# A change to a kernel

A Trainium2 kernel in raw Bass. Each change is traced through the code before it is run; then its result is given, and at the end why.

## The inputs

From the reference program:

~~~python
kernel_name = 'mk_gnn_resnorm_d1_gnn_r64_0eac73'
_drawn_inputs = setup_inputs
def setup_inputs(seed: int=0):
    np.random.seed(seed)
    _w = jnp.asarray
    def _rec_inputs():
        import jax
        import jax.numpy as jnp
        _gk = jax.random.key(seed)
        x = -0.000202 + 1 * jax.random.normal(jax.random.fold_in(_gk, 1), (100000, 128), jnp.float32)
        src = jax.random.randint(jax.random.fold_in(_gk, 2), (50000,), 0, 100000, jnp.int32)
        dst = jnp.minimum((100000 * jax.random.uniform(jax.random.fold_in(_gk, 3), (50000,)) ** 2.0).astype(jnp.int32), 99999)
        _o = jnp.argsort(dst, stable=True)
        src = src[_o]
        dst = dst[_o]
        return (x, src, dst)
    x, src, dst = _rec_inputs()
    def _L0_gnn_setup():
        import jax, jax.numpy as jnp
        import numpy as np
        N_NODES = 50000
        N_EDGES = 12500
        IN_CH = 128
        OUT_CH = 128
        key = jax.random.key(seed)
        k1, k2, k3, k4 = jax.random.split(key, 4)
        x = jax.random.normal(k1, (N_NODES, IN_CH), dtype=jnp.float32)
        edge_index = jax.random.randint(k2, (2, N_EDGES), 0, N_NODES, dtype=jnp.int64)
        W = jax.random.normal(k3, (OUT_CH, IN_CH), dtype=jnp.float32) / np.sqrt(IN_CH)
        b = jax.random.normal(k4, (OUT_CH,), dtype=jnp.float32) * 0.01
        agg_weight = jnp.ones((1,), dtype=jnp.float32)
        return {'x': x, 'edge_index': edge_index, 'W': W, 'b': b, 'agg_weight': agg_weight}
    _L0_gnn_all = _L0_gnn_setup()
    _L0_gnn_in = {k: v for k, v in _L0_gnn_all.items() if k in ('W', 'b', 'agg_weight')}
    del _L0_gnn_all
    return {'x': x, 'src': src, 'dst': dst, 'L0_gnn_W': _L0_gnn_in['W'], 'L0_gnn_b': _L0_gnn_in['b'], 'L0_gnn_agg_weight': _L0_gnn_in['agg_weight']}
def setup_inputs(seed=0):
    import zlib
    import numpy as np
    out = dict(_drawn_inputs(seed))
    spreads = {}
    factors = {'L0_gnn_b': 8.0}
    for name, (base, spread) in spreads.items():
        noise = np.random.default_rng([zlib.crc32(name.encode()), seed]).standard_normal(out[name].shape)
        drawn = base * np.exp(spread * noise) if base else spread * noise
        out[name] = jnp.asarray(drawn.astype(out[name].dtype))
    for name, factor in factors.items():
        out[name] = (out[name] * factor).astype(out[name].dtype)
    return out
~~~

## The kernel

This version passes the check below. Parts that the changes do not touch are left out, as marked.

~~~python
import concourse.bass as bass
from concourse import mybir
from contextlib import ExitStack
def gnn_resnorm_kernel(nc, x, src, dst, W, b, agg_weight, hi_scratch, out, most=128):
    f32, i32 = mybir.dt.float32, mybir.dt.int32
    bf16, f16 = mybir.dt.bfloat16, mybir.dt.float16
    ALU, ACT, AX = mybir.AluOpType, mybir.ActivationFunctionType, mybir.AxisListType.X
    P = 128
    N, D = x.shape
    E = src.shape[0]
    GN = 4 * P
    G = N // GN
    PL = (N - G * GN) // 4
    GA = G + 1
    NP = GA // 2
    NB = 5 * NP
    TAIL = 64
    FIRST = [-(-2 * GN * k // 5) for k in range(6)]
    WIN = [(FIRST[k] - TAIL) % GN for k in range(5)]
    WIDTH = [FIRST[k + 1] - FIRST[k] + TAIL for k in range(5)]
    SW = max(WIDTH) + max(WIDTH) % 2
    TAIL_FROM = 2 * GN - 5 * TAIL
    LO = 16
    LO_BITS = 4
    HI = 64
    NS = HI * LO // 2
    C = -(-E // P)
    BC = 16
    B = -(-C // BC)
    CA = B * BC
    KB = 4
    PAD = 1 << 17
    FULL = 1 << 30
    RING = 8
    R = 4
    RX = 8
    EPS = 1e-5
    assert NS >= NB and 1 << LO_BITS == LO and CA <= KB * P and GA % R == 0 and GN == 512 and NB <= 512 and N <= 1 << 17
    ctx = ExitStack()
    with ctx:
        def sb(name, shape, dt=f32):
            return ctx.enter_context(nc.sbuf_tensor(name, shape, dt))
        def sem(name):
            return ctx.enter_context(nc.semaphore(name))
        def at_least(eng, s, count):
            if not isinstance(count, int) or count > 0:
                eng.wait_ge(s, count)
        ones = sb("ones", [P, P])
        ident = sb("ident", [P, P])
# ... lines 50 to 56 left out
        part = sb("part", [P, 1])
# ... lines 58 to 61 left out
        b_bc = sb("b_bc", [P, D])
        aw = sb("aw", [P, 1])
        b_res = sb("b_res", [3, D])
        b_parts = sb("b_parts", [3, 3, D], bf16)
        b_acc = sb("b_acc", [3, D])
        b3 = sb("b3", [P, D], bf16)
# ... lines 68 to 82 left out
        w1_col = sb("w1_col", [P, KB * P])
        ratio_col = sb("ratio_col", [P, KB * P])
        w2_col = sb("w2_col", [P, KB * P])
# ... lines 86 to 97 left out
        most_hi = sb("most_hi", [HI, 1])
        most_all = sb("most_all", [1, 1])
        over = sb("over", [1, 1], i32)
# ... lines 101 to 107 left out
        tab1, tab2 = turned[:, 0:NB], turned[:, NB:2 * NB]
        emp, low4 = (turned[:, i * NB:(i + 1) * NB].bitcast(i32) for i in (2, 3))
        tabi = sb("tabi", [P, NB], i32)
        tabq = sb("tabq", [P, NB], i32)
        table = sb("table", [P, NB, 2], i32)
        now = sb("now", [P, RX // 2, 5, 2], i32)
        xg = sb("xg", [P, RX // 2, 5, D])
        with ExitStack() as sorting:
            def sort_sb(name, shape, dt):
                return sorting.enter_context(nc.sbuf_tensor(name, shape, dt))
            oh_lo = sort_sb("oh_lo", [P, B, BC, LO], bf16)
            oh_hi = sort_sb("oh_hi", [P, B, BC, HI], bf16)
            hi_row = sort_sb("hi_row", [P, 2, BC * P], bf16)
            oh_hiT = sort_sb("oh_hiT", [P, 2, BC * P], bf16)
# ... lines 122 to 138 left out
        baw = sb("baw", [P, D])
# ... lines 140 to 152 left out
        bank = [ctx.enter_context(nc.psum_tensor(f"bank{i}", [P, 512], f32)) for i in range(8)]
        TABLES = bank[0:2]
        PREFIX = bank[2:4]
        SORT = bank[4:6]
        SAME = bank[6:8]
        AGG, OUT, DEG = bank[0:2], bank[2:4] + bank[6:8], bank[4:6]
# ... lines 159 to 168 left out
        s_cvt = sem("s_cvt")
# ... lines 170 to 173 left out
        s_excess = sem("s_excess")
        s_excess_row = sem("s_excess_row")
        s_spill = sem("s_spill")
        s_spilled = sem("s_spilled")
        s_origin = sem("s_origin")
        s_zero = sem("s_zero")
        s_mx = sem("s_mx")
        s_mxT = sem("s_mxT")
        s_over = sem("s_over")
        s_hrow = [sem(f"s_hrow{i}") for i in range(2)]
        s_hiT = sem("s_hiT")
        s_prefix = sem("s_prefix")
        s_bnow = sem("s_bnow")
        s_same = sem("s_same")
        s_samec = sem("s_samec")
        s_q = sem("s_q")
        s_own = sem("s_own")
        s_place_at = sem("s_place_at")
        s_beyond = sem("s_beyond")
        s_slot = sem("s_slot")
        s_oh = sem("s_oh")
        s_oh2 = sem("s_oh2")
        s_place = sem("s_place")
        s_clean = sem("s_clean")
        s_dec = sem("s_dec")
        s_idx = sem("s_idx")
        s_g0 = [sem(f"s_g0_{i}") for i in range(RX // 2)]
        s_g12 = [sem(f"s_g12_{i}") for i in range(RX // 2)]
        s_g34 = [sem(f"s_g34_{i}") for i in range(RX // 2)]
        s_x = [sem(f"s_x{i}") for i in range(R)]
        s_st = [sem(f"s_st{i}") for i in range(R)]
        s_sel = sem("s_sel")
        s_agg = sem("s_agg")
        s_aggc = sem("s_aggc")
        s_out = sem("s_out")
        s_h = sem("s_h")
        s_stats = sem("s_stats")
        s_mv = sem("s_mv")
        s_std = sem("s_std")
        s_rstd = sem("s_rstd")
        s_y = sem("s_y")
        z_seed = sem("z_seed")
        z_init = sem("z_init")
        z_xg = sem("z_xg")
        z_hg = sem("z_hg")
        z_pT = sem("z_pT")
        z_xgT = sem("z_xgT")
        z_msg_ps = sem("z_msg_ps")
        z_eq = sem("z_eq")
        z_msg = sem("z_msg")
        z_comb = sem("z_comb")
        z_hnew = sem("z_hnew")
        z_now = sem("z_now")
# ... lines 227 to 234 left out
        def lagging(first, second):
            for k in range(B):
                first(k, k % 2, lambda lo, hi, k=k: second(k - 1, 1 - k % 2, lo, hi) if k else None)
            second(B - 1, (B - 1) % 2, 0, C - (B - 1) * BC)
        def rounds(eng, stages):
            def step(stage, many, v):
                g = many * (SPAN * R) + v
                pair = many * (SPAN * R // 2) + v // 2
                turns = many * SPAN + v // R
                pair_turns = many * (SPAN * R // RX) + v // RX
                stage(g, v % R, turns, pair, v % RX // 2, pair_turns)
            def static(i):
                for stage, lag in stages:
                    if 0 <= i - lag < GA:
                        step(stage, 0, i - lag)
# ... lines 250 to 257 left out
        SPAN = 4
# ... lines 259 to 261 left out
        def _(sp):
# ... lines 263 to 273 left out
            sp.dma_start(w_sb[:], W).then_inc(s_w, 16)
            sp.dma_start(b_bc[:], b.rearrange("(o d) -> o d", o=1).broadcast_to([P, D])).then_inc(s_w, 16)
            sp.dma_start(aw[:], agg_weight.rearrange("(o d) -> o d", o=1).broadcast_to([P, 1])).then_inc(s_w, 16)
            sp.wait_ge(s_rows, 1)
            sp.dma_start(hi_scratch.rearrange("(k r p) -> r k p", r=P, p=P), hi_rows[:]).then_inc(s_scratch, 16)
            sp.wait_ge(s_scratch, 16)
            def load_rows(k):
                at_least(sp, s_hiT, k - 1)
                sp.dma_start(hi_row[:, k % 2], hi_scratch[k * (BC * P):(k + 1) * (BC * P)].rearrange(
                    "(o n) -> o n", o=1).broadcast_to([P, BC * P])).then_inc(s_hrow[k % 2], 16)
            load_rows(0)
            load_rows(1)
            sp.wait_ge(s_excess, 1)
            sp.dma_start(excess_row[:].rearrange("o (h c) -> o h c", h=HI), excess[:]).then_inc(s_excess_row, 16)
            sp.wait_ge(s_spill, 2)
            sp.dma_start(spilled[:], spill_row[:, 0:NS].rearrange("o (h c) -> o h c", h=HI)).then_inc(s_spilled, 16)
            for k in range(2, B):
                load_rows(k)
            sp.wait_ge(s_over, 1)
            flag = sp.value_load(over[0:1, 0:1], min_val=0, max_val=1)
            with sp.If(flag):
# ... lines 295 to 298 left out
                def pass_group(g, rows, p):
                    sp.wait_ge(z_store, g * 16 + 16)
                    sp.dma_start(h[0:p, 0], rows).then_inc(z_h, 16)
                    sp.wait_ge(z_norm, g + 1)
                    sp.dma_start(rows, h[0:p, 0]).then_inc(z_store, 16)
# ... lines 304 to 307 left out
            with sp.Else():
                sp.wait_ge(s_place, C)
                def load(g, u, n, pair, m, mn):
                    at_least(sp, s_h, g - R + 1)
                    if isinstance(g, int) and g == G:
                        sp.dma_start(xt[0:PL, u], x[G * GN:N, :].rearrange("(p j) d -> p j d", j=4)).then_inc(s_x[u], 16)
                    else:
                        sp.dma_start(xt[:, u], x[bass.ds(g * GN, GN), :].rearrange("(p j) d -> p j d", j=4)
                                     ).then_inc(s_x[u], 16)
                def store(g, u, n, pair, m, mn):
                    sp.wait_ge(s_y, 4 * g + 4)
                    if isinstance(g, int) and g == G:
                        sp.dma_start(out[G * GN:N, :].rearrange("(p j) d -> p j d", j=4), y[0:PL, u]).then_inc(s_st[u], 16)
                    else:
                        sp.dma_start(out[bass.ds(g * GN, GN), :].rearrange("(p j) d -> p j d", j=4), y[:, u]
                                     ).then_inc(s_st[u], 16)
# ... lines 324 to 327 left out
        def _(pool):
# ... lines 329 to 350 left out
            nc.gpsimd.memset(before_now[:], 0.0).then_inc(s_const, 1)
            nc.gpsimd.memset(b3[:], 0.0).then_inc(s_const, 1)
            pool.wait_ge(s_const, 13)
            pool.wait_ge(s_cvt, 6)
            nc.gpsimd.tensor_copy(src_idx[:], src_col[:]).then_inc(z_init, 1)
            nc.gpsimd.tensor_copy(dst_idx[:], dst_col[:]).then_inc(z_init, 1)
            nc.gpsimd.memset(xg[:], 0.0).then_inc(s_clean, 1)
            pool.wait_ge(s_over, 1)
            flag = pool.value_load(over[0:1, 0:1], min_val=0, max_val=1)
            last_node = pool.to_reg(N - 1)
            with pool.If(flag):
                pool.wait_ge(s_place, C)
                nc.gpsimd.memset(xg1[:], 0.0).then_inc(z_init, 1)
                nc.gpsimd.memset(hg[:], 0.0).then_inc(z_init, 1)
# ... lines 365 to 382 left out
            with pool.Else():
                pool.wait_ge(s_clean, 1)
                def gather(g, u, n, pair, m, mn):
                    if u % 2 == 0:
                        pool.wait_ge(s_idx, pair + 1)
                        pool.nop(nofuse=True)
                    for k, landed in ((0, s_g0), (1, s_g12), (2, s_g12)) if u % 2 == 0 else ((3, s_g34), (4, s_g34)):
                        nc.gpsimd.indirect_dma_start(
                            out=xg[:, m, k], out_offset=None, in_=x,
                            in_offset=bass.IndirectOffsetOnAxis(ap=now[:, m, k, 0:1], axis=0)).then_inc(landed[m], 16)
                rounds(pool, [(gather, 0)])
        @block.tensor
        def _(pe):
            pe.wait_ge(s_const, 4)
            pe.wait_ge(s_w, 48)
            nc.tensor.transpose(bank[7][:, 0:P], w_sb[:], ident[:]).then_inc(s_cols, 1)
            def turn_rows(to, rows):
                for k in range(KB):
                    last = nc.tensor.transpose(to[:, k * P:(k + 1) * P], rows[:, k, :], ident[:])
                last.then_inc(s_cols, 1)
# ... lines 403 to 409 left out
                                            start=(k == 0 and i == 0), stop=(k == B - 1 and i == BC - 1),
                                            skip_group_check=True)
            last.then_inc(s_hist, 1)
            pe.wait_ge(s_rows, 7)
            turn_rows(bank[0], turn[:, 0])
            turn_rows(bank[3], word1[:].bitcast(f32))
            turn_rows(bank[2], word2[:].bitcast(f32))
            turn_rows(bank[6], turn[:, 3])
            turn_rows(bank[1], turn[:, 4])
            pe.wait_ge(s_mx, 1)
            nc.tensor.transpose(SORT[1][0:1, 0:HI], most_hi[:], ident[0:HI, 0:HI]).then_inc(s_mxT, 1)
            pe.wait_ge(s_zero, 1)
            pe.wait_ge(s_cvt, 6)
            def count(k, q, place_some):
                hot = lambda i: oh_hiT[:, q, i * P:(i + 1) * P]
                def prefix():
                    at_least(pe, s_bnow, k - 1)
                    for i in range(BC):
                        left = BC - i
                        nc.tensor.matmul(PREFIX[q][0:HI, (i + 1) * LO:(BC + 1) * LO].rearrange("h (c l) -> h c l", l=LO),
                                         oh_hi[:, k, i], oh_lo[:, k, i].unsqueeze(1).broadcast_to([P, left, LO]),
                                         start=(i == 0), stop=False, skip_group_check=True)
                    if k:
                        pe.wait_ge(s_bnow, k)
                        carried = before_now[:, 1 - q, BC * LO:(BC + 1) * LO]
                    else:
                        pe.wait_ge(s_origin, 2)
                        carried = origin[:]
                    nc.tensor.matmul(PREFIX[q][0:HI, 0:(BC + 1) * LO].rearrange("h (c l) -> h c l", l=LO),
                                     ident_bf[:, 0:HI], carried.unsqueeze(1).broadcast_to([P, BC + 1, LO]),
                                     start=False, stop=True, skip_group_check=True).then_inc(s_prefix, 1)
                def same(c):
                    at_least(pe, s_samec, k * 4 + (c - 1))
                    nc.tensor.matmul(SAME[c % 2][:], ident_bf[:], not_earlier[:].rearrange("p c e -> p (c e)"),
                                     start=True, stop=False, skip_group_check=True)
                    for j in range(4):
                        last = nc.tensor.matmul(SAME[c % 2][:, j * P:(j + 1) * P], hot(4 * c + j), hot(4 * c + j),
                                                start=False, stop=True, skip_group_check=True)
                    last.then_inc(s_same, 1)
                def add(c):
                    pe.wait_ge(s_samec, k * 4 + (c + 1))
                    for j in range(4):
                        i = 4 * c + j
                        ranks = SORT[q][:, i * LO:(i + 1) * LO]
                        nc.tensor.matmul(ranks, hot(i), before_now[:, q, i * LO:(i + 1) * LO], start=True, stop=False,
                                         skip_group_check=True)
                        last = nc.tensor.matmul(ranks, same_hi[:, c % 2, j], oh_lo[:, k, i], start=False, stop=True,
                                                skip_group_check=True)
                    return last
                prefix()
                pe.wait_ge(s_hiT, k + 1)
                same(0)
                same(1)
                place_some(0, 4)
                pe.wait_ge(s_bnow, k + 1)
                at_least(pe, s_own, k - 1)
                add(0)
                same(2)
                add(1)
                same(3)
                place_some(4, 8)
                add(2)
                add(3).then_inc(s_q, 1)
                place_some(8, BC)
            def place(k, q, lo, hi):
                for i in range(lo, hi):
                    pe.wait_ge(s_oh, k * (2 * BC) + (2 * i + 2))
                    pe.wait_ge(s_oh2, k * BC + (i + 1))
                    for w, hot in ((0, oh_s1[:, i % RING]), (1, oh_s2[:, i % RING])):
                        last = nc.tensor.matmul(TABLES[w][:, 0:NB], hot, oh_t[:, i % RING], start=(k == 0 and i == 0),
                                                stop=False, skip_group_check=True)
                    last.then_inc(s_place, 1)
            lagging(count, place)
            pe.wait_ge(s_over, 1)
            flag = pe.value_load(over[0:1, 0:1], min_val=0, max_val=1)
            with pe.If(flag):
                pe.wait_ge(s_dec, 2)
                with pe.Fori(0, C) as c:
                    pe.wait_ge(z_xg, 16 * c + 16)
                    nc.tensor.transpose(pT, xg1[:], ident[:]).then_inc(z_pT, 1)
                    pe.wait_ge(z_xgT, 2 * c + 2)
                    nc.tensor.matmul(pR, ones[:], diag[:], start=True, stop=True)
                    nc.tensor.matmul(pM, xgT[:], wT[:], start=True, stop=True).then_inc(z_msg_ps, 1)
                    pe.wait_ge(z_msg, c + 1)
                    pe.wait_ge(z_eq, c + 1)
                    nc.tensor.matmul(pC, eq[:], msg[:], start=True, stop=True).then_inc(z_comb, 1)
            with pe.Else():
                pe.wait_ge(s_dec, 2)
                def aggregate(g, u, n, pair, m, mn):
                    last_group = isinstance(g, int) and g == GA - 1
                    h, q = u // 2, u % 2
                    if q == 0:
                        parts = [(m, h, 0, TAIL, WIDTH[0]), (m, h, 1, 0, WIDTH[1]), (m, h, 2, 0, GN - WIN[2])]
                        pe.wait_ge(s_g0[m], 16 * mn + 16)
                        pe.wait_ge(s_g12[m], 32 * mn + 32)
                        pe.wait_ge(s_sel, 5 * pair + 3)
                    else:
                        parts = [(m, h, 2, GN - WIN[2], WIDTH[2]), (m, h, 3, 0, WIDTH[3]), (m, h, 4, 0, WIDTH[4])]
                        pe.wait_ge(s_g34[m], 32 * mn + 32)
                        if last_group:
                            pe.wait_ge(s_sel, 5 * pair + 5)
                        else:
                            m1 = (m + 1) % (RX // 2)
                            parts.append((m1, 1 - h, 0, 0, TAIL))
                            pe.wait_ge(s_g0[m1], 16 * mn + (32 if m1 == 0 else 16))
                            pe.wait_ge(s_sel, 5 * pair + 6)
                    at_least(pe, s_aggc, 2 * g - 2)
                    for of_deg in (False, True):
                        for i, (ring, half, k, lo, hi) in enumerate(parts):
                            at = (WIN[k] + lo) % GN
                            if of_deg:
                                last = nc.tensor.matmul(DEG[q][:, at:at + hi - lo], ones_deg[:], selh[:, half, k, lo:hi],
                                                        start=(i == 0), stop=(i == len(parts) - 1), skip_group_check=True)
                            else:
                                nc.tensor.matmul(AGG[q][:, at:at + hi - lo], xg[:, ring, k], sel[:, half, k, lo:hi],
                                                 start=(i == 0), stop=(i == len(parts) - 1), skip_group_check=True)
                    last.then_inc(s_agg, 1)
                def project(g, u, n, pair, m, mn):
                    pe.wait_ge(s_aggc, 2 * g + 2)
                    at_least(pe, s_h, g - 3)
                    q = u % 2
                    for j in range(4):
                        nodes = slice(j * P, (j + 1) * P)
                        nc.tensor.matmul(OUT[u][:, nodes], aggT[:, q, nodes], wT[:], start=(j == 0), stop=False,
                                         skip_group_check=True)
                        last = nc.tensor.matmul(OUT[u][:, nodes], deg[:, q, nodes], b3[:], start=False, stop=True,
                                                skip_group_check=True)
                    last.then_inc(s_out, 1)
                rounds(pe, [(aggregate, 0), (project, 1)])
        @block.vector
        def _(dve):
            step_no = [0]
            def after(ins):
                step_no[0] += 1
                ins.then_inc(s_bp, 1)
                dve.wait_ge(s_bp, step_no[0])
            V = nc.vector
            LSR, LSL, AND, OR, XOR = (ALU.logical_shift_right, ALU.logical_shift_left, ALU.bitwise_and,
# ... lines 548 to 572 left out
            for k in range(B):
# ... lines 574 to 576 left out
                V.tensor_tensor(oh_hi[:, k], hi_col[:, cols].unsqueeze(2).broadcast_to([P, BC, HI]),
                                iota_hi[:].unsqueeze(1).broadcast_to([P, BC, HI]), ALU.is_equal).then_inc(s_ohk, 1)
            dve.wait_ge(s_dst, 48)
            V.tensor_scalar(e2[:], dst_rows[:], 4, 16, LSR, LSL)
            after(V.tensor_scalar(e0[:], pos[:], 16, None, LSL))
            V.tensor_scalar(word1[:], e2[:], FULL, None, OR)
            V.tensor_scalar(e1[:], dst_rows[:], 15, 25, AND, LSL)
            after(V.tensor_scalar(e0[:], e0[:], FULL, None, OR))
            V.tensor_tensor(word2[:], e0[:], e1[:], OR).then_inc(s_rows, 1)
            V.tensor_copy(turn[:, 3], src_rows[:]).then_inc(s_rows, 1)
            V.tensor_copy(turn[:, 4], dst_rows[:]).then_inc(s_rows, 1)
            V.tensor_copy(ident_bf[:], ident[:])
            V.tensor_scalar(not_earlier[:], later[:].unsqueeze(1).broadcast_to([P, 4, P]), -1.0, None, ALU.add
                            ).then_inc(s_zero, 1)
            V.memset(spill_row[:, 0:1], 0.0).then_inc(s_spill, 1)
            dve.wait_ge(s_cvt, 6)
            after(V.reciprocal(ratio_col[:], w1_col[:]))
            V.tensor_tensor(ratio_col[:], w2_col[:], ratio_col[:], ALU.mult).then_inc(s_zero, 1)
            dve.wait_ge(s_hist, 1)
            after(V.tensor_copy(counts[:], SORT[0][0:HI, 0:LO]))
            heads, tails = (counts[:].rearrange("h (c two) -> h c two", two=2)[:, :, i] for i in range(2))
            V.scalar_tensor_tensor(excess[:], heads, -float(P), tails, ALU.add, ALU.add).then_inc(s_excess, 1)
            dve.wait_ge(s_excess_row, 16)
            V.tensor_tensor_scan(spill_row[:, 1:NS + 1], excess_row[:], zero_row[:], 0.0, ALU.add, ALU.max
                                 ).then_inc(s_spill, 1)
            dve.wait_ge(s_spilled, 16)
            origins = origin[0:HI].rearrange("h (c two) -> h c two", two=2)
            V.tensor_copy(origins[:, :, 0], spilled[:]).then_inc(s_origin, 1)
            V.tensor_tensor(origins[:, :, 1], spilled[:], heads, ALU.add).then_inc(s_origin, 1)
            after(V.tensor_tensor(head_end[:], spilled[:], heads, ALU.add))
            V.tensor_reduce(most_hi[:], head_end[:], AX, ALU.max).then_inc(s_mx, 1)
            def rank(k, q, hots_some):
                dve.wait_ge(s_hrow[q], 16 * (k // 2) + 16)
                at_least(dve, s_q, k - 1)
                V.tensor_scalar(oh_hiT[:, q], hi_row[:, q], part[:], None, ALU.is_equal).then_inc(s_hiT, 1)
                hots_some(0, BC)
                dve.wait_ge(s_q, k + 1)
                V.tensor_tensor(own[:], SORT[q][:, 0:BC * LO].rearrange("p (c l) -> p c l", l=LO),
                                oh_lo[:, k], ALU.mult).then_inc(s_own, 1)
                dve.wait_ge(s_own, k + 1)
                V.tensor_reduce(place_at[:], own[:], AX, ALU.add).then_inc(s_place_at, 1)
                dve.wait_ge(s_place_at, k + 1)
                V.tensor_scalar(beyond[:], place_at[:], float(P), None, ALU.is_ge).then_inc(s_beyond, 1)
                dve.wait_ge(s_beyond, k + 1)
                V.scalar_tensor_tensor(slot[:, q], beyond[:], -float(P), place_at[:], ALU.mult, ALU.add).then_inc(s_slot, 1)
                V.tensor_tensor(t_now[:, q], beyond[:], t_col[:, k * BC:(k + 1) * BC], ALU.add).then_inc(s_slot, 1)
            def spread(k, q, lo, hi):
                dve.wait_ge(s_slot, 2 * k + 2)
                for i in range(lo, hi):
                    at_least(dve, s_place, k * BC + (i - RING + 1))
                    V.tensor_scalar(oh_s1[:, i % RING], iota_nb[:, 0:P], slot[:, q, i:i + 1],
                                    w1_col[:, k * BC + i:k * BC + i + 1], ALU.is_equal, ALU.mult).then_inc(s_oh, 1)
                    V.tensor_scalar(oh_t[:, i % RING], iota_nb[:], t_now[:, q, i:i + 1], None, ALU.is_equal).then_inc(s_oh, 1)
            dve.wait_ge(s_mxT, 1)
            after(V.tensor_reduce(most_all[:], SORT[1][0:1, 0:HI], AX, ALU.max))
            V.tensor_scalar(over[:], most_all[:], float(most), None, ALU.is_gt).then_inc(s_over, 1)
            lagging(rank, spread)
            after(V.tensor_copy(b_parts[:, 0], b_bc[0:3]))
            after(V.tensor_tensor(b_res[:], b_bc[0:3], b_parts[:, 0], ALU.subtract))
            after(V.tensor_copy(b_parts[:, 1], b_res[:]))
            after(V.tensor_tensor(b_acc[:], b_res[:], b_parts[:, 1], ALU.subtract))
            after(V.tensor_copy(b_parts[:, 2], b_acc[:]))
            after(V.tensor_scalar(b_acc[:], b_parts[:, 0], ident[0:3, 0:1], None, ALU.mult))
            after(V.scalar_tensor_tensor(b_res[:], b_parts[:, 1], ident[0:3, 1:2], b_acc[:], ALU.mult, ALU.add))
            after(V.scalar_tensor_tensor(b3[0:3], b_parts[:, 2], ident[0:3, 2:3], b_res[:], ALU.mult, ALU.add))
            dve.wait_ge(s_place, C)
            V.tensor_copy(tab1, TABLES[0][:, 0:NB]).then_inc(s_dec, 1)
            V.tensor_copy(tab2, TABLES[1][:, 0:NB]).then_inc(s_dec, 1)
            dve.wait_ge(s_dec, 2)
            i1, i2 = tab1.bitcast(i32), tab2.bitcast(i32)
            V.tensor_scalar(emp, i1, FULL, FULL, XOR, AND)
            V.tensor_scalar(low4, i2, 15 << 25, 25, AND, LSR)
            after(V.tensor_scalar(tabi[:], i1, 8191 << 16, 12, AND, LSR))
            after(V.tensor_tensor(low4, low4, tabi[:], OR))
            after(V.tensor_scalar(tabi[:], emp, 30, None, LSR))
            after(V.scalar_tensor_tensor(table[:, :, 0], tabi[:], part[:], low4, ALU.mult, ALU.add))
            after(V.tensor_scalar(emp, emp, 20, None, LSR))
            after(V.tensor_scalar(tabq[:], i2, (GN - 1) << 16, 16, AND, LSR))
            after(V.tensor_tensor(table[:, :, 1], tabq[:], emp, OR))
            flag = dve.value_load(over[0:1, 0:1], min_val=0, max_val=1)
            with dve.If(flag):
                dve.wait_ge(z_init, 4)
                after(V.tensor_scalar(baw[:], b_bc[:], aw[:], None, ALU.mult))
                with dve.Fori(0, C) as c:
                    mine = src_col[:, bass.ds(c, 1)]
                    V.tensor_copy(now_dst[:], dst_idx[:, bass.ds(c, 1)]).then_inc(z_now, 1)
                    V.tensor_copy(now_src[:], src_idx[:, bass.ds(c, 1)]).then_inc(z_now, 1)
                    dve.wait_ge(z_pT, c + 1)
                    V.tensor_copy(xgT[:], pT).then_inc(z_xgT, 1)
                    V.tensor_scalar(diag[:], ident[:], mine, None, ALU.mult).then_inc(z_xgT, 1)
                    dve.wait_ge(z_msg_ps, c + 1)
                    V.scalar_tensor_tensor(msg[:], pM, aw[:], baw[:], ALU.mult, ALU.add).then_inc(z_msg, 1)
                    V.tensor_scalar(eq[:], pR, mine, None, ALU.is_equal).then_inc(z_eq, 1)
                    dve.wait_ge(z_eq, c + 1)
                    V.scalar_tensor_tensor(junk[:], eq[:], 1.0, earlier[:], ALU.mult, ALU.mult,
                                           accum_out=cnt[:]).then_inc(z_cnt, 1)
                    dve.wait_ge(z_cnt, 3 * c + 1)
                    V.tensor_scalar(skip[:], cnt[:], 1.0, float(1 << 20), ALU.min, ALU.mult).then_inc(z_cnt, 1)
                    dve.wait_ge(z_cnt, 3 * c + 2)
                    V.tensor_tensor(widx[:], skip[:], mine, ALU.add).then_inc(z_cnt, 1)
                    dve.wait_ge(z_comb, c + 1)
                    dve.wait_ge(z_hg, 16 * c + 16)
                    dve.wait_ge(z_cnt, 3 * c + 3)
                    V.tensor_tensor(msg[:], pC, hg[:], ALU.add).then_inc(z_hnew, 1)
                def layernorm(p, g):
                    dve.wait_ge(z_h, 16 * g + 16)
                    hh, qq = h[0:p, 0], xt[0:p, 0]
                    V.tensor_reduce(st[0:p, 0, :], hh, AX, ALU.add).then_inc(z_var, 1)
                    dve.wait_ge(z_var, 5 * g + 1)
                    V.tensor_scalar(st[0:p, 1, :], st[0:p, 0, :], 1.0 / D, None, ALU.mult).then_inc(z_var, 1)
                    dve.wait_ge(z_var, 5 * g + 2)
                    V.tensor_tensor(hh, hh, st[0:p, 1, :].unsqueeze(2).broadcast_to([p, 4, D]), ALU.subtract
                                    ).then_inc(z_var, 1)
                    dve.wait_ge(z_var, 5 * g + 3)
                    V.tensor_tensor(qq, hh, hh, ALU.mult).then_inc(z_sq, 1)
                    dve.wait_ge(z_sq, g + 1)
                    V.tensor_reduce(st[0:p, 2, :], qq, AX, ALU.add).then_inc(z_var, 1)
                    dve.wait_ge(z_var, 5 * g + 4)
                    V.tensor_scalar(st[0:p, 0, :], st[0:p, 2, :], 1.0 / D, EPS, ALU.mult, ALU.add).then_inc(z_var, 1)
                    dve.wait_ge(z_std, 2 * g + 1)
                    V.reciprocal(st[0:p, 2, :], st[0:p, 3, :]).then_inc(z_std, 1)
                    dve.wait_ge(z_std, 2 * g + 2)
                    V.tensor_tensor(hh, hh, st[0:p, 2, :].unsqueeze(2).broadcast_to([p, 4, D]), ALU.mult
                                    ).then_inc(z_norm, 1)
                with dve.Fori(0, G) as g:
                    layernorm(P, g)
                layernorm(PL, G)
            with dve.Else():
                def fetch(g, u, n, pair, m, mn):
                    if u % 2 == 0:
                        at_least(dve, s_agg, g - (RX - 2))
                        V.tensor_copy(now[:, m].rearrange("p k w -> p (k w)"),
                                      table[:, bass.ds(pair * 5, 5)].rearrange("p k w -> p (k w)")).then_inc(s_idx, 1)
                def select(g, u, n, pair, m, mn):
                    if u % 2 == 0:
                        dve.wait_ge(s_idx, pair + 1)
                        at_least(dve, s_agg, g - (R - 2))
                    for k in (0, 1, 2) if u % 2 == 0 else (3, 4):
                        V.tensor_scalar(sel[:, u // 2, k, 0:WIDTH[k]], iota_win[:, WIN[k]:WIN[k] + WIDTH[k]],
                                        now[:, m, k, 1:2], None, ALU.is_equal).then_inc(s_sel, 1)
                def add_x(g, u, n, pair, m, mn):
                    dve.wait_ge(s_out, g + 1)
                    dve.wait_ge(s_x[u], 16 * n + 16)
                    at_least(dve, s_y, 4 * g - 4 * R + 4)
                    V.scalar_tensor_tensor(h[:, u].rearrange("p j d -> p (j d)"), OUT[u][:], aw[:],
                                           xt[:, u].rearrange("p j d -> p (j d)"), ALU.mult, ALU.add).then_inc(s_h, 1)
                def moments(g, u, n, pair, m, mn):
                    dve.wait_ge(s_h, g + 1)
                    for j in range(4):
                        V.bn_stats(stats[:, u, j], h[:, u, j]).then_inc(s_stats, 1)
                def combine(g, u, n, pair, m, mn):
                    dve.wait_ge(s_stats, 4 * g + 4)
                    dve.nop(nofuse=True)
                    for j in range(4):
                        V.bn_aggr(mv[:, u, j], stats[:, u, j]).then_inc(s_mv, 1)
                def invert(g, u, n, pair, m, mn):
                    dve.wait_ge(s_std, g + 1)
                    V.reciprocal(rstd[:, u], std[:, u]).then_inc(s_rstd, 1)
                def recentre(g, u, n, pair, m, mn):
                    dve.wait_ge(s_rstd, 2 * g + 1)
                    V.scalar_tensor_tensor(shift[:, u], mv[:, u, :, 0], -1.0, rstd[:, u], ALU.mult, ALU.mult
                                           ).then_inc(s_rstd, 1)
# ... lines 739 to 741 left out
        def _(act):
            act.wait_ge(s_cols, 1)
            nc.scalar.copy(wT[:], bank[7][:, 0:P]).then_inc(s_cvt, 1)
            for turned_back, (column, turned) in enumerate(((t_col, bank[0]), (w1_col, bank[3]), (w2_col, bank[2]),
                                                            (src_col, bank[6]), (dst_col, bank[1]))):
                act.wait_ge(s_cols, 4 + turned_back)
                nc.scalar.copy(column[:], turned[:]).then_inc(s_cvt, 1)
            def clip(k, q, scale_some):
                act.wait_ge(s_prefix, k + 1)
                at_least(act, s_q, k - 1)
                nc.scalar.copy(before_now[0:HI, q], PREFIX[q][0:HI, 0:(BC + 1) * LO]).then_inc(s_bnow, 1)
                def same(c):
                    act.wait_ge(s_same, k * 4 + (c + 1))
                    nc.scalar.activation(same_hi[:, c % 2].rearrange("p j e -> p (j e)"), SAME[c % 2][:], ACT.Relu
                                         ).then_inc(s_samec, 1)
                scale_some(0, 4)
                same(0)
                same(1)
                scale_some(4, 8)
                same(2)
                same(3)
                scale_some(8, BC)
            def second_word(k, q, lo, hi):
                for i in range(lo, hi):
                    act.wait_ge(s_oh, k * (2 * BC) + (2 * i + 1))
                    at_least(act, s_place, k * BC + (i - RING + 1))
                    nc.scalar.activation(oh_s2[:, i % RING], oh_s1[:, i % RING], ACT.Copy, scale=ratio_col[:, k * BC + i:k * BC + i + 1]
                                         ).then_inc(s_oh2, 1)
            act.wait_ge(s_zero, 2)
            lagging(clip, second_word)
            act.wait_ge(s_over, 1)
            flag = act.value_load(over[0:1, 0:1], min_val=0, max_val=1)
            with act.If(flag):
                def root(p, g):
                    act.wait_ge(z_var, 5 * g + 5)
                    nc.scalar.activation(st[0:p, 3, :], st[0:p, 0, :], ACT.Sqrt).then_inc(z_std, 1)
                with act.Fori(0, G) as g:
                    root(P, g)
                root(PL, G)
            with act.Else():
                def keep_sums(g, u, n, pair, m, mn):
                    act.wait_ge(s_agg, g + 1)
                    at_least(act, s_out, g - 1)
                    nc.scalar.copy(aggT[:, u % 2], AGG[u % 2][:]).then_inc(s_aggc, 1)
                    nc.scalar.copy(deg[:, u % 2], DEG[u % 2][:]).then_inc(s_aggc, 1)
                def spread_of(g, u, n, pair, m, mn):
                    act.wait_ge(s_mv, 4 * g + 4)
                    nc.scalar.activation(std[:, u], mv[:, u, :, 1], ACT.Sqrt, bias=eps[:]).then_inc(s_std, 1)
                def normalise(g, u, n, pair, m, mn):
                    act.wait_ge(s_rstd, 2 * g + 2)
                    at_least(act, s_st[u], 16 * n)
                    for j in range(4):
                        nc.scalar.activation(y[:, u, j], h[:, u, j], ACT.Identity, bias=shift[:, u, j:j + 1],
                                             scale=rstd[:, u, j:j + 1]).then_inc(s_y, 1)
                rounds(act, [(keep_sums, 0), (spread_of, 2), (normalise, 3)])
_INS = ['x', 'src', 'dst', 'L0_gnn_W', 'L0_gnn_b', 'L0_gnn_agg_weight']
def kernel(**inputs):
# ... lines 799 to 804 left out
    for name in _INS:
        a = _np.ascontiguousarray(inputs[name])
        arrays[f"in_{name}"] = a
        args.append(nc.dram_tensor(f"in_{name}", a.shape, _mybir.dt.from_np(a.dtype), kind="ExternalInput").ap())
    slots = 4 * 128 * 128
    args.append(nc.dram_tensor("hi_scratch", (slots,), _mybir.dt.bfloat16, kind="Internal").ap())
    args.append(nc.dram_tensor("out_0", inputs['x'].shape, _mybir.dt.float32, kind="ExternalOutput").ap())
# ... lines 812 to 815 left out
~~~

## The check

Each version is built for the chip and then run in the instruction-level simulator with its race detector on. The run must end, and the outputs must be finite and agree with the reference within bounds. A version can fail by a data race, a semaphore race, a deadlock, NaN or inf, wrong values, a read of memory that it has not written, or a refusal by the build. The simulator fills memory that was never written with NaN and refuses most reads of bytes that still belong to an earlier tile.

## Change 1, to the kernel above

~~~diff
--- before.py
+++ after.py
@@ -180,6 +180,9 @@
         s_mx = sem("s_mx")
         s_mxT = sem("s_mxT")
         s_over = sem("s_over")
+        s_ratio = sem("s_ratio")
+        s_dec1 = sem("s_dec1")
+        s_dec2 = sem("s_dec2")
         s_hrow = [sem(f"s_hrow{i}") for i in range(2)]
         s_hiT = sem("s_hiT")
         s_prefix = sem("s_prefix")
@@ -195,7 +198,6 @@
         s_oh2 = sem("s_oh2")
         s_place = sem("s_place")
         s_clean = sem("s_clean")
-        s_dec = sem("s_dec")
         s_idx = sem("s_idx")
         s_g0 = [sem(f"s_g0_{i}") for i in range(RX // 2)]
         s_g12 = [sem(f"s_g12_{i}") for i in range(RX // 2)]
@@ -214,6 +216,7 @@
         s_y = sem("s_y")
         z_seed = sem("z_seed")
         z_init = sem("z_init")
+        z_baw = sem("z_baw")
         z_xg = sem("z_xg")
         z_hg = sem("z_hg")
         z_pT = sem("z_pT")
@@ -416,8 +419,6 @@
             turn_rows(bank[2], word2[:].bitcast(f32))
             turn_rows(bank[6], turn[:, 3])
             turn_rows(bank[1], turn[:, 4])
-            pe.wait_ge(s_mx, 1)
-            nc.tensor.transpose(SORT[1][0:1, 0:HI], most_hi[:], ident[0:HI, 0:HI]).then_inc(s_mxT, 1)
             pe.wait_ge(s_zero, 1)
             pe.wait_ge(s_cvt, 6)
             def count(k, q, place_some):
@@ -456,13 +457,20 @@
                         last = nc.tensor.matmul(ranks, same_hi[:, c % 2, j], oh_lo[:, k, i], start=False, stop=True,
                                                 skip_group_check=True)
                     return last
-                prefix()
+                if k:
+                    prefix()
                 pe.wait_ge(s_hiT, k + 1)
                 same(0)
                 same(1)
+                if k == 0:
+                    prefix()
+                    pe.wait_ge(s_mx, 1)
+                    nc.tensor.transpose(SORT[1][0:1, 0:HI], most_hi[:], ident[0:HI, 0:HI]).then_inc(s_mxT, 1)
                 place_some(0, 4)
                 pe.wait_ge(s_bnow, k + 1)
                 at_least(pe, s_own, k - 1)
+                if k == 1:
+                    pe.wait_ge(s_over, 1)
                 add(0)
                 same(2)
                 add(1)
@@ -483,7 +491,8 @@
             pe.wait_ge(s_over, 1)
             flag = pe.value_load(over[0:1, 0:1], min_val=0, max_val=1)
             with pe.If(flag):
-                pe.wait_ge(s_dec, 2)
+                pe.wait_ge(s_dec1, 1)
+                pe.wait_ge(s_dec2, 1)
                 with pe.Fori(0, C) as c:
                     pe.wait_ge(z_xg, 16 * c + 16)
                     nc.tensor.transpose(pT, xg1[:], ident[:]).then_inc(z_pT, 1)
@@ -494,7 +503,8 @@
                     pe.wait_ge(z_eq, c + 1)
                     nc.tensor.matmul(pC, eq[:], msg[:], start=True, stop=True).then_inc(z_comb, 1)
             with pe.Else():
-                pe.wait_ge(s_dec, 2)
+                pe.wait_ge(s_dec1, 1)
+                pe.wait_ge(s_dec2, 1)
                 def aggregate(g, u, n, pair, m, mn):
                     last_group = isinstance(g, int) and g == GA - 1
                     h, q = u // 2, u % 2
@@ -589,16 +599,30 @@
             V.tensor_scalar(not_earlier[:], later[:].unsqueeze(1).broadcast_to([P, 4, P]), -1.0, None, ALU.add
                             ).then_inc(s_zero, 1)
             V.memset(spill_row[:, 0:1], 0.0).then_inc(s_spill, 1)
-            dve.wait_ge(s_cvt, 6)
-            after(V.reciprocal(ratio_col[:], w1_col[:]))
-            V.tensor_tensor(ratio_col[:], w2_col[:], ratio_col[:], ALU.mult).then_inc(s_zero, 1)
+            def first_hots(k):
+                dve.wait_ge(s_hrow[k], 16)
+                V.tensor_scalar(oh_hiT[:, k], hi_row[:, k], part[:], None, ALU.is_equal).then_inc(s_hiT, 1)
+            first_hots(0)
+            first_hots(1)
             dve.wait_ge(s_hist, 1)
             after(V.tensor_copy(counts[:], SORT[0][0:HI, 0:LO]))
             heads, tails = (counts[:].rearrange("h (c two) -> h c two", two=2)[:, :, i] for i in range(2))
             V.scalar_tensor_tensor(excess[:], heads, -float(P), tails, ALU.add, ALU.add).then_inc(s_excess, 1)
+            after(V.tensor_copy(b_parts[:, 0], b_bc[0:3]))
+            after(V.tensor_tensor(b_res[:], b_bc[0:3], b_parts[:, 0], ALU.subtract))
+            after(V.tensor_copy(b_parts[:, 1], b_res[:]))
+            after(V.tensor_tensor(b_acc[:], b_res[:], b_parts[:, 1], ALU.subtract))
+            after(V.tensor_copy(b_parts[:, 2], b_acc[:]))
+            after(V.tensor_scalar(b_acc[:], b_parts[:, 0], ident[0:3, 0:1], None, ALU.mult))
+            after(V.scalar_tensor_tensor(b_res[:], b_parts[:, 1], ident[0:3, 1:2], b_acc[:], ALU.mult, ALU.add))
+            after(V.scalar_tensor_tensor(b3[0:3], b_parts[:, 2], ident[0:3, 2:3], b_res[:], ALU.mult, ALU.add))
             dve.wait_ge(s_excess_row, 16)
             V.tensor_tensor_scan(spill_row[:, 1:NS + 1], excess_row[:], zero_row[:], 0.0, ALU.add, ALU.max
                                  ).then_inc(s_spill, 1)
+            dve.wait_ge(s_cvt, 6)
+            early = 4 * BC
+            after(V.reciprocal(ratio_col[:, 0:early], w1_col[:, 0:early]))
+            V.tensor_tensor(ratio_col[:, 0:early], w2_col[:, 0:early], ratio_col[:, 0:early], ALU.mult).then_inc(s_ratio, 1)
             dve.wait_ge(s_spilled, 16)
             origins = origin[0:HI].rearrange("h (c two) -> h c two", two=2)
             V.tensor_copy(origins[:, :, 0], spilled[:]).then_inc(s_origin, 1)
@@ -606,10 +630,19 @@
             after(V.tensor_tensor(head_end[:], spilled[:], heads, ALU.add))
             V.tensor_reduce(most_hi[:], head_end[:], AX, ALU.max).then_inc(s_mx, 1)
             def rank(k, q, hots_some):
-                dve.wait_ge(s_hrow[q], 16 * (k // 2) + 16)
-                at_least(dve, s_q, k - 1)
-                V.tensor_scalar(oh_hiT[:, q], hi_row[:, q], part[:], None, ALU.is_equal).then_inc(s_hiT, 1)
+                if k > 1:
+                    dve.wait_ge(s_hrow[q], 16 * (k // 2) + 16)
+                    dve.wait_ge(s_q, k - 1)
+                    V.tensor_scalar(oh_hiT[:, q], hi_row[:, q], part[:], None, ALU.is_equal).then_inc(s_hiT, 1)
+                if k == 1:
+                    dve.wait_ge(s_mxT, 1)
+                    after(V.tensor_reduce(most_all[:], SORT[1][0:1, 0:HI], AX, ALU.max))
+                    V.tensor_scalar(over[:], most_all[:], float(most), None, ALU.is_gt).then_inc(s_over, 1)
                 hots_some(0, BC)
+                if k == 1:
+                    after(V.reciprocal(ratio_col[:, early:], w1_col[:, early:]))
+                    V.tensor_tensor(ratio_col[:, early:], w2_col[:, early:], ratio_col[:, early:], ALU.mult
+                                    ).then_inc(s_ratio, 1)
                 dve.wait_ge(s_q, k + 1)
                 V.tensor_tensor(own[:], SORT[q][:, 0:BC * LO].rearrange("p (c l) -> p c l", l=LO),
                                 oh_lo[:, k], ALU.mult).then_inc(s_own, 1)
@@ -627,36 +660,31 @@
                     V.tensor_scalar(oh_s1[:, i % RING], iota_nb[:, 0:P], slot[:, q, i:i + 1],
                                     w1_col[:, k * BC + i:k * BC + i + 1], ALU.is_equal, ALU.mult).then_inc(s_oh, 1)
                     V.tensor_scalar(oh_t[:, i % RING], iota_nb[:], t_now[:, q, i:i + 1], None, ALU.is_equal).then_inc(s_oh, 1)
-            dve.wait_ge(s_mxT, 1)
-            after(V.tensor_reduce(most_all[:], SORT[1][0:1, 0:HI], AX, ALU.max))
-            V.tensor_scalar(over[:], most_all[:], float(most), None, ALU.is_gt).then_inc(s_over, 1)
             lagging(rank, spread)
-            after(V.tensor_copy(b_parts[:, 0], b_bc[0:3]))
-            after(V.tensor_tensor(b_res[:], b_bc[0:3], b_parts[:, 0], ALU.subtract))
-            after(V.tensor_copy(b_parts[:, 1], b_res[:]))
-            after(V.tensor_tensor(b_acc[:], b_res[:], b_parts[:, 1], ALU.subtract))
-            after(V.tensor_copy(b_parts[:, 2], b_acc[:]))
-            after(V.tensor_scalar(b_acc[:], b_parts[:, 0], ident[0:3, 0:1], None, ALU.mult))
-            after(V.scalar_tensor_tensor(b_res[:], b_parts[:, 1], ident[0:3, 1:2], b_acc[:], ALU.mult, ALU.add))
-            after(V.scalar_tensor_tensor(b3[0:3], b_parts[:, 2], ident[0:3, 2:3], b_res[:], ALU.mult, ALU.add))
+            dve.wait_ge(s_over, 1)
+            flag = dve.value_load(over[0:1, 0:1], min_val=0, max_val=1)
             dve.wait_ge(s_place, C)
-            V.tensor_copy(tab1, TABLES[0][:, 0:NB]).then_inc(s_dec, 1)
-            V.tensor_copy(tab2, TABLES[1][:, 0:NB]).then_inc(s_dec, 1)
-            dve.wait_ge(s_dec, 2)
+            V.tensor_copy(tab1, TABLES[0][:, 0:NB]).then_inc(s_dec1, 1)
+            dve.wait_ge(s_dec1, 1)
+            dve.wait_ge(s_dec2, 1)
             i1, i2 = tab1.bitcast(i32), tab2.bitcast(i32)
-            V.tensor_scalar(emp, i1, FULL, FULL, XOR, AND)
-            V.tensor_scalar(low4, i2, 15 << 25, 25, AND, LSR)
-            after(V.tensor_scalar(tabi[:], i1, 8191 << 16, 12, AND, LSR))
-            after(V.tensor_tensor(low4, low4, tabi[:], OR))
-            after(V.tensor_scalar(tabi[:], emp, 30, None, LSR))
-            after(V.scalar_tensor_tensor(table[:, :, 0], tabi[:], part[:], low4, ALU.mult, ALU.add))
-            after(V.tensor_scalar(emp, emp, 20, None, LSR))
-            after(V.tensor_scalar(tabq[:], i2, (GN - 1) << 16, 16, AND, LSR))
-            after(V.tensor_tensor(table[:, :, 1], tabq[:], emp, OR))
-            flag = dve.value_load(over[0:1, 0:1], min_val=0, max_val=1)
+            def decode(lo, hi):
+                c = slice(lo, hi)
+                V.tensor_scalar(emp[:, c], i1[:, c], FULL, FULL, XOR, AND)
+                V.tensor_scalar(low4[:, c], i2[:, c], 15 << 25, 25, AND, LSR)
+                after(V.tensor_scalar(tabi[:, c], i1[:, c], 8191 << 16, 12, AND, LSR))
+                after(V.tensor_tensor(low4[:, c], low4[:, c], tabi[:, c], OR))
+                after(V.tensor_scalar(tabi[:, c], emp[:, c], 30, None, LSR))
+                after(V.scalar_tensor_tensor(table[:, c, 0], tabi[:, c], part[:], low4[:, c], ALU.mult, ALU.add))
+                after(V.tensor_scalar(emp[:, c], emp[:, c], 20, None, LSR))
+                after(V.tensor_scalar(tabq[:, c], i2[:, c], (GN - 1) << 16, 16, AND, LSR))
+                after(V.tensor_tensor(table[:, c, 1], tabq[:, c], emp[:, c], OR))
+            head = 5 * (RX // 2)
+            decode(0, head)
             with dve.If(flag):
                 dve.wait_ge(z_init, 4)
-                after(V.tensor_scalar(baw[:], b_bc[:], aw[:], None, ALU.mult))
+                V.tensor_scalar(baw[:], b_bc[:], aw[:], None, ALU.mult).then_inc(z_baw, 1)
+                dve.wait_ge(z_baw, 1)
                 with dve.Fori(0, C) as c:
                     mine = src_col[:, bass.ds(c, 1)]
                     V.tensor_copy(now_dst[:], dst_idx[:, bass.ds(c, 1)]).then_inc(z_now, 1)
@@ -702,8 +730,12 @@
                     layernorm(P, g)
                 layernorm(PL, G)
             with dve.Else():
+                for pair in range(RX // 2):
+                    V.tensor_copy(now[:, pair].rearrange("p k w -> p (k w)"),
+                                  table[:, pair * 5:pair * 5 + 5].rearrange("p k w -> p (k w)")).then_inc(s_idx, 1)
+                decode(head, NB)
                 def fetch(g, u, n, pair, m, mn):
-                    if u % 2 == 0:
+                    if u % 2 == 0 and not (isinstance(g, int) and g < RX):
                         at_least(dve, s_agg, g - (RX - 2))
                         V.tensor_copy(now[:, m].rearrange("p k w -> p (k w)"),
                                       table[:, bass.ds(pair * 5, 5)].rearrange("p k w -> p (k w)")).then_inc(s_idx, 1)
@@ -762,13 +794,15 @@
                 same(3)
                 scale_some(8, BC)
             def second_word(k, q, lo, hi):
+                act.wait_ge(s_ratio, 1 if k < 4 else 2)
                 for i in range(lo, hi):
                     act.wait_ge(s_oh, k * (2 * BC) + (2 * i + 1))
                     at_least(act, s_place, k * BC + (i - RING + 1))
                     nc.scalar.activation(oh_s2[:, i % RING], oh_s1[:, i % RING], ACT.Copy, scale=ratio_col[:, k * BC + i:k * BC + i + 1]
                                          ).then_inc(s_oh2, 1)
-            act.wait_ge(s_zero, 2)
             lagging(clip, second_word)
+            act.wait_ge(s_place, C)
+            nc.scalar.copy(tab2, TABLES[1][:, 0:NB]).then_inc(s_dec2, 1)
             act.wait_ge(s_over, 1)
             flag = act.value_load(over[0:1, 0:1], min_val=0, max_val=1)
             with act.If(flag):
~~~

### Trace

1. Hunks in order.
 - Semaphores: `s_ratio`, `s_dec1`, `s_dec2`, `z_baw` added, `s_dec` removed.
 - PE: the `most_hi` transpose into SORT[1] (bank 5) moves from before `count` into `count(0)`. At k=0 `prefix` follows `same(0)`, `same(1)`. At k=1 an `s_over` wait precedes `add(0)`. Both branches wait on `s_dec1` and `s_dec2`.
 - DVE: the `oh_hiT` halves for k=0,1 are built early, the bias split (`b_parts`, `b_res`, `b_acc`, `b3`) moves ahead of the scan, `ratio_col` is made in two pieces (`s_ratio`), and `over` is computed in `rank(1)`.
 - DVE: `decode` runs in two column ranges, four `now` copies precede the second, `fetch` skips g<8, and `baw` uses `z_baw`.
 - ACT: waits on `s_ratio`, and copies `tab2` from bank 1.

2. Constants: N=100000, G=195, GA=196, NP=98, NB=490, C=391, BC=16, B=25, `early`=64, `head`=20, RX=8.

3. Early one-hots. SP issues `load_rows(0)` and `load_rows(1)` with `at_least(sp, s_hiT, k - 1)` at -1 and 0, so neither waits. They precede SP's `s_excess` wait. `first_hots(0)` and `(1)` wait 16 on their own semaphores, so no cycle with `s_excess` forms. `s_hiT` reaches 2. `load_rows(2)` waits for 1, meaning half 0 of `hi_row` has been read; `load_rows(3)` waits for 2. `rank(2)` waits `s_hrow[0]`>=32 and `s_q`>=1. The latter rides on `add(3)` of count 0, the last PE reader of `oh_hiT[:, 0]`, and MATMULs complete in program order by the Trainium skill's page on TensorE. `rank(24)` waits 16*12+16=208 and `s_q`>=23, the same arithmetic.

4. `part` is read earlier than before. Its writer is in left-out lines, so the printed lines cannot prove that order. DVE already reads constants `iota_hi` and `later` before this place.

5. Is the `b3` write now ahead of Pool's `memset(b3[:], 0.0)`? From the tensor, scalar and vector code printed after `s_hist`, no wait refers to `s_const`, and before the change the `b3` write had to be ordered as well. The ordering wait therefore lies in a left-out early part: DVE's opening, PE's lines before `last.then_inc(s_hist, 1)`, or SP's opening. DVE's opening precedes the new place; PE's reaches it through `dve.wait_ge(s_hist, 1)`; SP's reaches it through `s_hrow`. Thus the moved write inherits the order in each case. `b_bc` arrives under `pe.wait_ge(s_w, 48)`, which PE passes before issuing `s_hist`, so it too has landed.

6. Dropping `s_cvt` 6 ahead of `counts`: DVE reads bank 4 after `s_hist`. PE is then transposing into banks 0, 3, 2, 6, 1, and next bank 6 and 7 for `same`. The first later write to bank 4 is `add(0)` of count 0, behind `s_mx`, which DVE raises after `counts`. No collision.

7. PE at k=0. `same(0)` and `same(1)` write banks 6 and 7; ACT's copies out of both are covered by `s_cvt` 6, and `not_earlier` and `ident_bf` by `s_zero` 1, whose increment still exists. Then `prefix` waits `s_origin` 2, which DVE raises without needing PE beyond `s_hist`. `s_mx` follows on DVE. ACT's `clip(0)` waits `s_prefix` 1 before touching `same`, and PE does not need `s_samec` until after `s_bnow`. Order: same0, same1, prefix, transpose, `s_bnow` 1, add(0) at `s_samec` 1. No cycle.

8. Bank 5: the transpose result must survive until `rank(1)` reads it. `add` of count 0 uses `SORT[0]`; the first overwrite is count 1, behind `pe.wait_ge(s_over, 1)`. `over` is computed from `most_all` after `after(...)`, so the read of bank 5 has completed. Can this wait lock? PE in count 1 first runs `place_some(0, 4)`, needing `s_oh` from `hots_some` in `rank(1)`, which comes after `over` on DVE. `rank(1)` in turn needs only `s_mxT` and `rank(0)`'s `s_q` 1. It advances.

9. Ratio pieces. Columns 0:64 serve k=0..3, 64:512 the rest. Piece one is behind `s_cvt` 6, so `w1_col` and `w2_col` exist. `second_word(0)` needs `s_ratio` 1, raised before lagging. During `rank(1)`, `hots_some(0, BC)` needs `s_place`, then ACT with `s_ratio` 1: available. Piece two follows on DVE before the `s_q` 2 wait, and ACT asks for 2 only at k=4. Piece two's in-place product touches disjoint columns from those ACT reads.

10. `tab2` on ACT: after `s_place`>=391 it reads bank 1 while DVE reads bank 0, so no bank is shared. The copied words are normal fp32 (bit 30 set) or zero, and ACT already moves the same words into `w2_col` by `nc.scalar.copy`. DVE's `dve.wait_ge(s_dec2, 1)` precedes the first use of `i2`. PE waits both before AGG overwrites banks 0 and 1.

11. `decode(0, 20)` ends in `after`, as do its dependent steps. The first steps write `emp` and `low4` without a wait, but the following `after` on `tabi` comes later on the FIFO engine, and these lines keep the former order. All slices use one set of columns. The step counter: the If branch no longer calls `after`, and the Else branch calls it in `decode(head, NB)`. With `baw` still on `s_bp`, the Python counter would have been one ahead in Else; `z_baw` closes that.

12. Four copies fill `now[:, 0..3]` from table columns 0:20, and `s_idx` reaches 4. Pool's gathers for pairs 0..3 may start while columns 20:490 are decoded. Does anything writable alias `turned`? Its definition is left out. Gathers write `xg`, separately allocated; SP's loads into `xt` already ran beside decode, gated only by `s_place`. ACT and PE writes in the loop need `s_sel`, raised after the second decode.

13. `fetch`: g=8 gives pair 4, slot 0, waits `s_agg`>=2 and raises `s_idx` to 5, after the second decode's last wait. g=194 is pair 97, columns 485:490, `s_agg`>=188. For g=0..7 the skip needs g to be an int; `rounds` is partly left out. Its visible arithmetic, `many * (SPAN * R) + v`, makes a dynamic group at least 16 less the lag when the loop starts at many=1, but that start is unseen.

14. `value_load` on DVE now follows `dve.wait_ge(s_over, 1)`. New operands are fp32 SBUF or PSUM reads by DVE and ACT; Pool gains no PSUM operand. `scalar.copy` writes SBUF.

15. Weighing: no step yields a fault. The riskiest new access is the bank 5 read in `rank(1)`, closed by `pe.wait_ge(s_over, 1)` ahead of count 1's adds; next is the early `b3` write, closed by the inherited order. Remaining doubt sits in the left-out `rounds` and constants. The forecast is a pass.

Verdict before the run: it passes the check (chance of passing: 86 in 100).

### Result

The version passed the check. It also gave the right result on a Trainium2 chip.

## Why change 1 passed

A near version deadlocked:

~~~text
DeadlockException: Deadlock detected!
simulate(): machine quiescent with 33 timeline(s) still parked — deadlock:
  core 0 I-10549: parked on SemWait { wait: SyncWait { sync_type: semaphore, id: 164, ant_name: Some("s_agg"), wait_mode: sem_ge_imm, wait_value: Some(1), wait_reg: None }, receive_overhead_ns: 8 }
  core 0 I-167: parked on SemWait { wait: SyncWait { sync_type: semaphore, id: 167, ant_name: Some("s_h"), wait_mode: sem_ge_imm, wait_value: Some(1), wait_reg: None }, receive_overhead_ns: 0 }
[cut]
~~~

From that version to this one:

~~~diff
--- before.py
+++ after.py
@@ -217,4 +217,5 @@
         z_seed = sem("z_seed")
         z_init = sem("z_init")
+        z_baw = sem("z_baw")
         z_xg = sem("z_xg")
         z_hg = sem("z_hg")
@@ -683,5 +684,6 @@
             with dve.If(flag):
                 dve.wait_ge(z_init, 4)
-                after(V.tensor_scalar(baw[:], b_bc[:], aw[:], None, ALU.mult))
+                V.tensor_scalar(baw[:], b_bc[:], aw[:], None, ALU.mult).then_inc(z_baw, 1)
+                dve.wait_ge(z_baw, 1)
                 with dve.Fori(0, C) as c:
                     mine = src_col[:, bass.ds(c, 1)]
~~~

The easiest place to break is the Python counter in `after`. It raises `step_no` while the kernel is built, so code traced under `dve.If(flag)` counts even when the chip takes the Else branch, and `dve.wait_ge(s_bp, step_no[0])` is absolute.

This change puts `decode(head, NB)`, with its `after` calls, in the Else branch. In the near version `after(V.tensor_scalar(baw[:], ...))` still stood in the If branch. With the flag 0, `s_bp` stays one short, and the first `after` of the second decode waits for an increment that only a later instruction could give. DVE stops before any `select`, so `s_sel` stays 0, PE cannot issue `aggregate`, and `s_agg` and `s_h` stay 0.

That fits the message: the wait for `s_agg` 1 is likely ACT's `keep_sums` at g=0, and the one for `s_h` 1 likely SP's `load` at g=4. The `s_bp` wait is not in the printed part.

Here `baw` raises `z_baw` and `dve.wait_ge(z_baw, 1)` orders its reader, so the If branch no longer moves the counter. In the earlier kernel the same `after(... baw ...)` was harmless because no printed Else code called `after`. The rule comes from the code; the message agrees.

The trace in hindsight. The forecast was right. Step 11 decided it: it said the counter "would have been one ahead in Else" and named `z_baw`, which the near run bears out.

Three steps hold a false sentence. Step 7 says DVE raises `s_origin` "without needing PE beyond `s_hist`"; `dve.wait_ge(s_cvt, 6)` stands before it, and five of those six increments follow `turn_rows` transposes that PE issues after `s_hist`. No cycle forms, because PE issues them before `same(0)`. Step 14 calls the new operands fp32, but the four added copies of `table` into `now` read int32; nothing rests on it. Step 8's "needs only" holds for `rank(1)` only as far as `over` and the first one-hots: `hots_some(0, BC)` later waits on `s_place`, as step 9 says, and `rank(1)` then waits on `s_q` 2.

Steps 4, 5, 12 and 13 rested on left-out lines: the writer of `part`, the order of the `b3` memset, aliasing of `turned`, and where `rounds` starts its dynamic groups. The pass raised no fault in these on the simulated schedule, with the flag 0 branch; the other branch was not run.

To carry over. When a change adds waits driven by a build-time step counter to one branch of a runtime If/Else, check that the other branch does not advance the same counter.
